# A change to a kernel

A Trainium2 kernel in Tile for eight cores. Each change is traced through the code before it is run; then its result is given, and at the end why.

## The inputs

From the reference program:

~~~python
kernel_name = 'mk_xattn_ffn_d1_seqx_r4_f3a2e8'
~~~

The reference program's inputs, by name, type and shape, before any split over the cores:

~~~text
x: bfloat16 [8, 256, 256]
ctx_1024: bfloat16 [8, 256, 256]
mask_Bx1x1xS2_fk0: bfloat16 [8, 1, 1, 256]
L0_xattn_Wq: bfloat16 [256, 256]
L0_xattn_bq: bfloat16 [256]
L0_xattn_Wk: bfloat16 [256, 256]
L0_xattn_bk: bfloat16 [256]
L0_xattn_Wv: bfloat16 [256, 256]
L0_xattn_bv: bfloat16 [256]
L0_xattn_Wo: bfloat16 [256, 256]
L0_xattn_bo: bfloat16 [256]
L0_ffn_w_gate: bfloat16 [256, 8]
L0_ffn_c_fc: bfloat16 [8, 256, 768]
L0_ffn_c_proj: bfloat16 [8, 384, 256]
~~~

## The kernel

This version passes the check below.

~~~python
import numpy as np
import concourse.bass as bass
import concourse.tile as tile
from concourse import mybir
F32 = mybir.dt.float32
BF16 = mybir.dt.bfloat16
AF = mybir.ActivationFunctionType
OP = mybir.AluOpType
AX = mybir.AxisListType
SHARD = ("core_a", "core_b", "hbm")
GROUPS = [list(range(8))]
H, DH, D, S, E, FF = 16, 16, 256, 256, 8, 384
CAP = 1024.0
def input_shard_spec():
    return {
        "x": (SHARD, None, None),
        "ctx_1024": (SHARD, None, None),
        "mask_Bx1x1xS2_fk0": (SHARD, None, None, None),
    }
def kernel(tc, ins, outs):
    nc = tc.nc
    out = outs[0]
    x_d = ins["x"][0].rearrange("(t p) d -> p t d", p=128)
    c_d = ins["ctx_1024"][0].rearrange("(t p) d -> p t d", p=128)
    m_d = ins["mask_Bx1x1xS2_fk0"][0, 0]
    ET = mybir.EngineType
    with (
        tc.sbuf_pool(name="w", bufs=1) as wp,
        tc.sbuf_pool(name="s", bufs=1) as sp,
        tc.sbuf_pool(name="r", bufs=3) as rp,
        tc.psum_pool(name="big", bufs=2) as pb,
        tc.psum_pool(name="ps", bufs=3) as ps,
        tc.manual_schedule(engines={ET.PE, ET.Activation, ET.DVE, ET.Pool}),
    ):
        x_sb = sp.tile([128, 2, D], BF16, name="x_sb")
        nc.sync.dma_start(out=x_sb[:], in_=x_d)
        c_sb = sp.tile([128, 2, D], BF16, name="c_sb")
        nc.scalar.dma_start(out=c_sb[:], in_=c_d)
        W = {}
        def loadw(n):
            t = wp.tile([128, 2, D], BF16, name=n)
            nc.sync.dma_start(out=t[:], in_=ins["L0_xattn_" + n].rearrange("(k p) n -> p k n", p=128))
            W[n] = t
        def loadb(n):
            t = wp.tile([128, 2], BF16, name=n)
            nc.sync.dma_start(out=t[:], in_=ins["L0_xattn_" + n].rearrange("(k p) -> p k", p=128))
            W[n] = t
        def loadr(n):
            t = wp.tile([128, D], BF16, name=n)
            nc.sync.dma_start(out=t[:], in_=ins["L0_xattn_" + n].rearrange("(o n) -> o n", o=1).broadcast_to([128, D]))
            W[n] = t
        loadw("Wk")
        loadw("Wq")
        loadb("bk")
        loadb("bq")
        mkb = wp.tile([128, 2], BF16, name="mkb")
        nc.sync.dma_start(out=mkb[:], in_=m_d.rearrange("o (k p) -> p (o k)", p=128))
        loadw("Wv")
        loadr("bv")
        wo = wp.tile([128, 2, D], BF16, name="wo")
        for m in range(2):
            nc.sync.dma_start(out=wo[64 * m : 64 * m + 64], in_=ins["L0_xattn_Wo"][128 * m : 128 * m + 128, :].rearrange("(g q) n -> q g n", g=2))
        W["bo"] = wp.tile([1, D], BF16, name="bo")
        nc.sync.dma_start(out=W["bo"][:], in_=ins["L0_xattn_bo"].rearrange("(o n) -> o n", o=1))
        wg = wp.tile([128, 2, E], BF16, name="wg")
        nc.sync.dma_start(out=wg[:], in_=ins["L0_ffn_w_gate"].rearrange("(k p) n -> p k n", p=128))
        fc, pj = [], []
        for e in range(E):
            t = wp.tile([128, 2, 2 * FF], BF16, name=f"fc{e}")
            nc.sync.dma_start(out=t[:], in_=ins["L0_ffn_c_fc"][e].rearrange("(k p) n -> p k n", p=128))
            fc.append(t)
            t = wp.tile([128, 3, D], BF16, name=f"pj{e}")
            nc.sync.dma_start(out=t[:], in_=ins["L0_ffn_c_proj"][e].rearrange("(k p) n -> p k n", p=128))
            pj.append(t)
        ones = wp.tile([128, 256], BF16, name="ones")
        nc.vector.memset(ones[:], 1.0)
        scr = {}
        def pace(n, cols=256):
            if "t" not in scr:
                scr["t"] = ps.tile([128, 256], F32, name="scr", tag="scr", bufs=1)
            for _ in range(n):
                nc.tensor.matmul(scr["t"][:, 0:cols], ones[:, 0:128], ones[:, 0:cols])
        pace(22, 128)
        warm = sp.tile([128, 1], F32, name="warm")
        nc.vector.memset(warm[:], 0.0)
        nc.scalar.activation(warm[:], warm[:], AF.Exp)
        ident = wp.tile([128, 128], BF16, name="ident")
        nc.gpsimd.memset(ident[:], 0.0)
        nc.gpsimd.affine_select(out=ident[:], in_=ident[:], compare_op=OP.not_equal, fill=1.0, base=0,
                                pattern=[[-1, 128]], channel_multiplier=1)
        mhalf = wp.tile([128, 1], F32, name="mhalf")
        nc.gpsimd.memset(mhalf[:], -0.5)
        eo = wp.tile([128, 2], F32, name="eo_sb")
        nc.vector.memset(eo[:, 0:1], 0.0)
        for r in range(4):
            nc.vector.memset(eo[32 * r : 32 * r + 16, 0:1], 1.0)
        nc.vector.tensor_scalar(eo[:, 1:2], eo[:, 0:1], -1.0, 1.0, OP.mult, OP.add)
        ebase = wp.tile([128, E], F32, name="ebase")
        nc.vector.memset(ebase[:], float(np.e))
        va = sp.tile([128, 2, H, DH + 1], BF16, name="va")
        nc.vector.memset(va[:], 1.0)
        def ln_stats(src):
            st = rp.tile([128, nc.vector.BN_STATS_DIM], F32, name="st", tag="st", bufs=4)
            mv = rp.tile([128, 2], F32, name="mv", tag="mv", bufs=4)
            rs = rp.tile([128, 1], F32, name="rs", tag="rs", bufs=4)
            nc.vector.bn_stats(st[:], src)
            nc.vector.bn_aggr(mv[:], st[:])
            nc.vector.tensor_scalar(rs[:], mv[:, 1:2], 1e-5, None, OP.add)
            nc.gpsimd.tensor_tensor(rs[:], rs[:], mhalf[:], OP.pow)
            return mv, rs
        def ln_apply(dst, src, mv, rs):
            nc.vector.tensor_scalar(dst, src, mv[:, 0:1], rs[:], OP.subtract, OP.mult)
        def transp(src, scratch=False):
            scr.pop("t", None) if scratch else None
            tp = ps.tile([128, 2, 128], BF16, name="tp", **(dict(tag="scr", bufs=1) if scratch else dict(tag="sm")))
            for k in range(2):
                nc.tensor.transpose(tp[:, k, :], src[:, k * 128 : (k + 1) * 128], ident[:])
            return tp
        mv0, rs0 = ln_stats(x_sb[:, 0, :])
        cT_ps = [pb.tile([128, 2048], BF16, name=f"cT_ps{k}", tag="big") for k in range(2)]
        cT = sp.tile([128, 2, S], BF16, name="cT")
        for k in range(2):
            for t in range(2):
                nc.tensor.transpose(cT_ps[k][:, t * 128 : (t + 1) * 128], c_sb[:, t, k * 128 : (k + 1) * 128], ident[:])
        nc.scalar.copy(cT[:, 0, :], cT_ps[0][:, 0:S])
        st1 = rp.tile([128, nc.vector.BN_STATS_DIM], F32, name="st", tag="st", bufs=4)
        nc.vector.bn_stats(st1[:], x_sb[:, 1, :])
        nc.vector.tensor_copy(cT[:, 1, :], cT_ps[1][:, 0:S])
        pace(3, 128)
        mv1 = rp.tile([128, 2], F32, name="mv", tag="mv", bufs=4)
        rs1 = rp.tile([128, 1], F32, name="rs", tag="rs", bufs=4)
        xn = sp.tile([128, 2, D], BF16, name="xn")
        ln_apply(xn[:, 0, :], x_sb[:, 0, :], mv0, rs0)
        k_ps = [ps.tile([128, S], F32, name=f"k_ps{m}", tag="sm") for m in range(2)]
        kz = [sp.tile([128, 2, S], BF16, name=f"kz{i}") for i in range(2)]
        bkz = sp.tile([128, 2, 2], F32, name="bkz")
        bqf = sp.tile([128, 2], F32, name="bqf")
        mk = sp.tile([128, 2], F32, name="mk")
        nc.gpsimd.tensor_tensor(bkz[:], eo[:].unsqueeze(2).broadcast_to([128, 2, 2]),
                                W["bk"][:].unsqueeze(1).broadcast_to([128, 2, 2]), OP.mult)
        nc.gpsimd.tensor_copy(bqf[:], W["bq"][:])
        def kevac(i, c, m, eng):
            cs = slice(c * 128, (c + 1) * 128)
            if eng is nc.scalar:
                nc.scalar.activation(kz[i][:, m, cs], k_ps[m][:, cs], AF.Identity, scale=eo[:, i : i + 1], bias=bkz[:, i, m : m + 1])
            else:
                nc.vector.tensor_scalar(kz[i][:, m, cs], k_ps[m][:, cs], eo[:, i : i + 1], bkz[:, i, m : m + 1], OP.mult, OP.add)
        xnT = [sp.tile([128, 2, 128], BF16, name=f"xnT{t}") for t in range(2)]
        qT = [sp.tile([128, 2, 128], BF16, name=f"qT{t}") for t in range(2)]
        def qproj(t, engs, first=False):
            for m in range(2):
                if first and m == 1:
                    q_ps = pb.tile([128, 2, 512], F32, name="q_ps", tag="big")[:, 0, 0:128]
                else:
                    q_ps = ps.tile([128, 128], F32, name="q_ps", tag="sm")[:]
                for k in range(2):
                    nc.tensor.matmul(q_ps, W["Wq"][:, k, m * 128 : (m + 1) * 128], xnT[t][:, k, :], start=(k == 0), stop=(k == 1))
                if engs[m] is nc.scalar:
                    nc.scalar.activation(qT[t][:, m, :], q_ps, AF.Identity, bias=bqf[:, m : m + 1])
                else:
                    nc.vector.tensor_scalar(qT[t][:, m, :], q_ps, bqf[:, m : m + 1], None, OP.add)
        for k in range(2):
            for m in range(2):
                nc.tensor.matmul(k_ps[m][:], W["Wk"][:, k, m * 128 : (m + 1) * 128], cT[:, k, :], start=(k == 0), stop=(k == 1))
        tp = transp(xn[:, 0, :], True)
        kevac(0, 0, 0, nc.vector)
        kevac(0, 0, 1, nc.scalar)
        nc.vector.tensor_copy(xnT[0][:], tp[:])
        kevac(1, 0, 1, nc.scalar)
        kevac(1, 0, 0, nc.vector)
        nc.vector.bn_aggr(mv1[:], st1[:])
        nc.vector.tensor_scalar(rs1[:], mv1[:, 1:2], 1e-5, None, OP.add)
        nc.gpsimd.tensor_tensor(rs1[:], rs1[:], mhalf[:], OP.pow)
        nc.gpsimd.tensor_scalar(mk[:], mkb[:], -1e9, None, OP.mult)
        qproj(0, (nc.vector, nc.scalar), True)
        pace(3)
        pt = {}
        def logits(t, g, k):
            lg = pb.tile([128, 2, 4, 128], F32, name="lg", tag="big")
            for j in range(4):
                for rr in range(2):
                    r = 2 * g + rr
                    m, pr = j // 2, j % 2
                    sl = slice(32 * r, 32 * r + 32)
                    nc.tensor.matmul(lg[:, rr, j, :], kz[pr][sl, m, k * 128 : (k + 1) * 128], qT[t][sl, m, :], tile_position=(32 * r, 0))
            p = rp.tile([128, 2, 4, 128], BF16, name="p", tag="p", bufs=5)
            nc.scalar.activation(p[:], lg[:], AF.Exp, bias=mk[:, k : k + 1], scale=0.25)
            pt[(t, g, k)] = p
        v_ps = {}
        def vproj(t):
            v_ps[t] = ps.tile([128, D], F32, name="v_ps", tag="sm")
            for k in range(2):
                nc.tensor.matmul(v_ps[t][:], cT[:, k, t * 128 : (t + 1) * 128], W["Wv"][:, k, :], start=(k == 0), stop=(k == 1))
        def vevac(t):
            nc.vector.tensor_tensor(va[:, t, :, 0:DH], v_ps[t][:].rearrange("p (h d) -> p h d", h=H),
                                    W["bv"][:].rearrange("p (h d) -> p h d", h=H), OP.add)
        o_t, rc, at, w_t = {}, {}, {}, {}
        x2 = [sp.tile([128, D], F32, name=f"x2_{t}") for t in range(2)]
        x2n = [sp.tile([128, D], BF16, name=f"x2n{t}") for t in range(2)]
        hT = [sp.tile([128, 2, 128], BF16, name=f"hT{t}") for t in range(2)]
        atT = [sp.tile([128, 2, 128], BF16, name=f"atT{t}") for t in range(2)]
        ok = [sp.tile([128, H], BF16, name=f"ok{t}") for t in range(2)]
        wt = [sp.tile([128, E], F32, name=f"wt{t}") for t in range(2)]
        sel = [sp.tile([128, E], BF16, name=f"sel{t}") for t in range(2)]
        def av(t, g, k):
            if k == 0:
                o_t[(t, g)] = ps.tile([128, 8, DH + 1], F32, name="o_ps", tag="sm")
            if g == 0 and k == 0:
                rc[t] = sp.tile([128, H, 1], F32, name=f"rc{t}")
                at[t] = sp.tile([128, H, DH], BF16, name=f"at{t}")
            for rr in range(2):
                for j in range(4):
                    m, pr = j // 2, j % 2
                    h = 8 * m + 2 * (2 * g + rr) + pr
                    nc.tensor.matmul(o_t[(t, g)][:, 4 * m + 2 * rr + pr, :], pt[(t, g, k)][:, rr, j, :], va[:, k, h, :],
                                     start=(k == 0 and rr == 0 and j == 0), stop=(k == 1 and rr == 1 and j == 3))
        def norm(t, g):
            hs_ = slice(8 * g, 8 * g + 8)
            o_ps = o_t[(t, g)]
            nc.vector.reciprocal(rc[t][:, hs_, :], o_ps[:, :, DH : DH + 1])
            nc.vector.tensor_tensor(at[t][:, hs_, :], o_ps[:, :, 0:DH], rc[t][:, hs_, :].broadcast_to([128, 8, DH]), OP.mult)
        def at_transp_pe(t, g):
            tpa[(t, g)] = ps.tile([128, 128], BF16, name="tpa", tag="sm")
            nc.tensor.transpose(tpa[(t, g)][:], at[t][:, 8 * g : 8 * g + 8, :].rearrange("p h d -> p (h d)"), ident[:])
        def at_evac(t, g):
            nc.vector.tensor_copy(atT[t][:, g, :], tpa[(t, g)][:])
        def at_transp(t, g):
            at_transp_pe(t, g)
            at_evac(t, g)
        tpa = {}
        def resid(t):
            w_t[t] = ps.tile([128, D], F32, name="w_ps", tag="sm")
            nc.tensor.matmul(w_t[t][:], ident[:], x_sb[:, t, :], start=True, stop=False)
            nc.tensor.matmul(w_t[t][:], ones[0:1, 0:128], W["bo"][:], start=False, stop=False)
        def oproj(t, g):
            nc.tensor.matmul(w_t[t][:], atT[t][:, g, :], wo[:, g, :], start=False, stop=(g == 1))
        def okay(t):
            okt = sp.tile([128, H], F32, name=f"okt{t}")
            rcf = rc[t][:].rearrange("p h o -> p (h o)")
            nc.gpsimd.tensor_scalar(okt[:], rcf, 1e-30, None, OP.is_ge)
            nc.gpsimd.tensor_scalar(rcf, rcf, 1e30, None, OP.is_le)
            nc.gpsimd.tensor_tensor(ok[t][:], okt[:], rcf, OP.mult)
        gx = {}
        def gate_pe(t):
            g_ps = ps.tile([128, E], F32, name="g_ps", tag="sm")
            for k in range(2):
                nc.tensor.matmul(g_ps[:], hT[t][:, k, :], wg[:, k, :], start=(k == 0), stop=(k == 1))
            gl = sp.tile([128, E], F32, name=f"gl{t}")
            nc.scalar.copy(gl[:], g_ps[:])
            gx[t] = gl
        def gate1(t):
            gl = gx[t]
            top = sp.tile([128, 8], F32, name=f"top{t}")
            ex = sp.tile([128, E], F32, name=f"ex{t}")
            nc.vector.max(top[:], gl[:])
            nc.gpsimd.tensor_scalar(ex[:], gl[:], top[:, 0:1], None, OP.subtract)
            nc.gpsimd.tensor_tensor(ex[:], ebase[:], ex[:], OP.pow)
            nc.gpsimd.tensor_scalar(sel[t][:], gl[:], top[:, 1:2], None, OP.is_ge)
            gx[t] = ex
        sms = [sp.tile([128, 1], F32, name=f"sm{t}") for t in range(2)]
        def gate2(t, i):
            ex = gx[t]
            if i == 0:
                nc.vector.reduce_sum(sms[t][:], ex[:], axis=AX.X)
            elif i == 1:
                nc.vector.reciprocal(sms[t][:], sms[t][:])
            else:
                nc.vector.scalar_tensor_tensor(wt[t][:], ex[:], sms[t][:], sel[t][:], OP.mult, OP.mult)
        hps, hs, acc = {}, {}, {}
        def up(t, e):
            hp = pb.tile([128, 2, 512], F32, name="hp", tag="big")
            for j in range(6):
                o_ = hp[:, j // 3, (j % 3) * 128 : (j % 3 + 1) * 128]
                for k in range(2):
                    nc.tensor.matmul(o_, fc[e][:, k, j * 128 : (j + 1) * 128], hT[t][:, k, :], start=(k == 0), stop=(k == 1))
            sl = rp.tile([128, 384], BF16, name="sl", tag="sl", bufs=3)
            nc.scalar.activation(sl[:], hp[:, 0, 0:384], AF.Silu)
            hps[(t, e)] = (hp, sl)
        def glu(t, e):
            hp, sl = hps.pop((t, e))
            hh = rp.tile([128, 384], BF16, name="hh", tag="hh", bufs=7)
            nc.vector.tensor_tensor(hh[:], hp[:, 1, 0:384], sl[:], OP.mult)
            hs[(t, e)] = hh
        res = [sp.tile([128, D], BF16, name=f"res{t}") for t in range(2)]
        every = [sp.tile([128, 8, D], BF16, name=f"every{t}") for t in range(2)]
        yps = {}
        def down_pe(t, e):
            hh = hs[(t, e)]
            yp = ps.tile([128, D], F32, name="yp", tag="sm")
            for j in range(3):
                nc.tensor.matmul(yp[:], hh[:, j * 128 : (j + 1) * 128], pj[e][:, j, :], start=(j == 0), stop=(j == 2))
            yps[(t, e)] = yp
        def accum(t, e):
            src = acc.get(t, x2[t])
            dst = res[t] if e == E - 1 else rp.tile([128, D], F32, name="acc", tag="acc", bufs=3)
            nc.vector.scalar_tensor_tensor(dst[:], yps[(t, e)][:], wt[t][:, e : e + 1], src[:], OP.mult, OP.add)
            acc[t] = dst
        def down(t, e):
            down_pe(t, e)
            accum(t, e)
        def send(t, pieces):
            n = 128 // pieces
            sls = [slice(i * n, (i + 1) * n) for i in range(pieces)]
            with tc.collective(replica_groups=GROUPS, shared_outs=[every[t][:]], sems=pieces) as cc:
                incs = [cc.remote_dma_broadcast_einops(every[t][s_], res[t][s_], remote_sem=r_, repeat="R p f -> S p R f")
                        for s_, r_ in zip(sls, cc.sems)]
                for s_, r_, i_ in zip(sls, cc.sems, incs):
                    cc.wait_inc(r_, i_, acquire=[every[t][s_]])
            for s_ in sls:
                nc.sync.dma_start(out=out.rearrange("r (t p) d -> p t r d", p=128)[s_, t], in_=every[t][s_])
        logits(0, 0, 0)
        kevac(0, 1, 1, nc.vector)
        kevac(0, 1, 0, nc.vector)
        kevac(1, 1, 0, nc.vector)
        kevac(1, 1, 1, nc.vector)
        ln_apply(xn[:, 1, :], x_sb[:, 1, :], mv1, rs1)
        logits(0, 0, 1)
        tp = transp(xn[:, 1, :])
        vproj(0)
        vproj(1)
        nc.vector.tensor_copy(xnT[1][:], tp[:])
        vevac(0)
        logits(0, 1, 0)
        vevac(1)
        qproj(1, (nc.vector, nc.vector))
        pace(1)
        logits(0, 1, 1)
        av(0, 0, 0)
        av(0, 0, 1)
        norm(0, 0)
        pace(2)
        logits(1, 0, 0)
        av(0, 1, 0)
        pace(2)
        av(0, 1, 1)
        norm(0, 1)
        at_transp(0, 0)
        logits(1, 0, 1)
        resid(0)
        at_transp(0, 1)
        oproj(0, 0)
        logits(1, 1, 0)
        oproj(0, 1)
        av(1, 0, 0)
        pace(3)
        mv, rs = ln_stats(w_t[0][:])
        nc.vector.tensor_copy(x2[0][:], w_t[0][:])
        okay(0)
        logits(1, 1, 1)
        pace(2)
        av(1, 0, 1)
        pace(4)
        norm(1, 0)
        ln_apply(x2n[0][:], x2[0][:], mv, rs)
        tp = transp(x2n[0][:])
        pace(1)
        nc.vector.tensor_copy(hT[0][:], tp[:])
        up(0, 0)
        av(1, 1, 0)
        av(1, 1, 1)
        norm(1, 1)
        gate_pe(0)
        at_transp_pe(1, 0)
        up(0, 1)
        at_evac(1, 0)
        gate1(0)
        glu(0, 0)
        at_transp_pe(1, 1)
        resid(1)
        up(0, 2)
        at_evac(1, 1)
        glu(0, 1)
        oproj(1, 0)
        oproj(1, 1)
        nc.scalar.copy(x2[1][:], w_t[1][:])
        down_pe(0, 0)
        up(0, 3)
        gate2(0, 0)
        glu(0, 2)
        gate2(0, 1)
        mv, rs = ln_stats(w_t[1][:])
        gate2(0, 2)
        nc.gpsimd.tensor_scalar(x2n[1][:], x2[1][:], mv[:, 0:1], rs[:], OP.subtract, OP.mult)
        okay(1)
        down_pe(0, 1)
        up(0, 4)
        glu(0, 3)
        accum(0, 0)
        accum(0, 1)
        units = [(t, e) for t in range(2) for e in range(E)]
        for i in range(5, 2 * E):
            down(*units[i - 3])
            if i - 3 == E - 1:
                send(0, 1)
            up(*units[i])
            if i == 6:
                gate_pe(1)
            glu(*units[i - 1])
            if i == 6:
                gate1(1)
            if i in (8, 9, 10):
                gate2(1, i - 8)
            if i == 5:
                tp = transp(x2n[1][:])
                nc.scalar.copy(hT[1][:], tp[:])
        down(*units[-3])
        down_pe(*units[-2])
        glu(*units[-1])
        accum(*units[-2])
        down(*units[-1])
        send(1, 2)
~~~

## The check

Each version is built for the chip and then run in the instruction-level simulator with its race detector on. The run must end, and the outputs must be finite and agree with the reference within bounds. A version can fail by a data race, a semaphore race, a deadlock, NaN or inf, wrong values, a read of memory that it has not written, or a refusal by the build. The simulator fills memory that was never written with NaN and refuses most reads of bytes that still belong to an earlier tile. Tile gives a tile its slot at its first write; tiles of one tag take their slots in the order in which the code first writes them, while other ready work may be reordered; a deadlock over slots is found when the kernel is built. The race detector takes semaphore waits and drains, with what follows from them, as order. Queue order serves between TensorE's matmuls and transposes, except in the row-tile case below; on another engine it does not order a compute instruction's write after an earlier compute instruction's read, whatever the distance. It also counts as data races, when nothing orders them, two engines on one PSUM bank and 32-partition quadrant, reads included; two matmuls from different row tiles of one tiling mode into one bank and quadrant; and two Pool instructions in which different Q7 cores both read or both write the same 16 partitions, the cores being counted from each operand's start partition. A wait on an engine's compute instruction covers its earlier compute instructions. Most reads of SBUF or PSUM bytes last written under another tensor's name are refused, padding included.

## Change 1, to the kernel above

~~~diff
--- before.py
+++ after.py
@@ -11,6 +11,8 @@
 GROUPS = [list(range(8))]
 H, DH, D, S, E, FF = 16, 16, 256, 256, 8, 384
 CAP = 1024.0
+OKW = 2048.0
+ALL_OK = 256 * (H * OKW + 2)
 def input_shard_spec():
     return {
         "x": (SHARD, None, None),
@@ -23,6 +25,7 @@
     x_d = ins["x"][0].rearrange("(t p) d -> p t d", p=128)
     c_d = ins["ctx_1024"][0].rearrange("(t p) d -> p t d", p=128)
     m_d = ins["mask_Bx1x1xS2_fk0"][0, 0]
+    low_d = nc.inline_tensor(np.tril(np.ones((8, 8), np.float32), -1), name="low")
     ET = mybir.EngineType
     with (
         tc.sbuf_pool(name="w", bufs=1) as wp,
@@ -199,9 +202,9 @@
         x2n = [sp.tile([128, D], BF16, name=f"x2n{t}") for t in range(2)]
         hT = [sp.tile([128, 2, 128], BF16, name=f"hT{t}") for t in range(2)]
         atT = [sp.tile([128, 2, 128], BF16, name=f"atT{t}") for t in range(2)]
-        ok = [sp.tile([128, H], BF16, name=f"ok{t}") for t in range(2)]
+        selok = [sp.tile([128, E + H], BF16, name=f"selok{t}") for t in range(2)]
+        sel = [selok[t][:, 0:E] for t in range(2)]
         wt = [sp.tile([128, E], F32, name=f"wt{t}") for t in range(2)]
-        sel = [sp.tile([128, E], BF16, name=f"sel{t}") for t in range(2)]
         def av(t, g, k):
             if k == 0:
                 o_t[(t, g)] = ps.tile([128, 8, DH + 1], F32, name="o_ps", tag="sm")
@@ -237,9 +240,9 @@
         def okay(t):
             okt = sp.tile([128, H], F32, name=f"okt{t}")
             rcf = rc[t][:].rearrange("p h o -> p (h o)")
-            nc.gpsimd.tensor_scalar(okt[:], rcf, 1e-30, None, OP.is_ge)
+            nc.gpsimd.tensor_scalar(okt[:], rcf, 1e-30, OKW, OP.is_ge, OP.mult)
             nc.gpsimd.tensor_scalar(rcf, rcf, 1e30, None, OP.is_le)
-            nc.gpsimd.tensor_tensor(ok[t][:], okt[:], rcf, OP.mult)
+            nc.gpsimd.tensor_tensor(selok[t][:, E : E + H], okt[:], rcf, OP.mult)
         gx = {}
         def gate_pe(t):
             g_ps = ps.tile([128, E], F32, name="g_ps", tag="sm")
@@ -255,7 +258,7 @@
             nc.vector.max(top[:], gl[:])
             nc.gpsimd.tensor_scalar(ex[:], gl[:], top[:, 0:1], None, OP.subtract)
             nc.gpsimd.tensor_tensor(ex[:], ebase[:], ex[:], OP.pow)
-            nc.gpsimd.tensor_scalar(sel[t][:], gl[:], top[:, 1:2], None, OP.is_ge)
+            nc.gpsimd.tensor_scalar(sel[t], gl[:], top[:, 1:2], None, OP.is_ge)
             gx[t] = ex
         sms = [sp.tile([128, 1], F32, name=f"sm{t}") for t in range(2)]
         def gate2(t, i):
@@ -265,7 +268,7 @@
             elif i == 1:
                 nc.vector.reciprocal(sms[t][:], sms[t][:])
             else:
-                nc.vector.scalar_tensor_tensor(wt[t][:], ex[:], sms[t][:], sel[t][:], OP.mult, OP.mult)
+                nc.vector.scalar_tensor_tensor(wt[t][:], ex[:], sms[t][:], sel[t], OP.mult, OP.mult)
         hps, hs, acc = {}, {}, {}
         def up(t, e):
             hp = pb.tile([128, 2, 512], F32, name="hp", tag="big")
@@ -298,16 +301,129 @@
         def down(t, e):
             down_pe(t, e)
             accum(t, e)
-        def send(t, pieces):
+        cm = sp.tile([1, E + H], F32, name="cm")
+        cbad = sp.tile([1, 2], F32, name="cbad")
+        call = sp.tile([1, 8, E], F32, name="call")
+        cmine = sp.tile([1, E], F32, name="cmine")
+        ctree = sp.tile([1, 4, E], F32, name="ctree")
+        flag = sp.tile([1, 1], mybir.dt.int32, name="flag")
+        def guard_counts():
+            c_ps = ps.tile([1, E + H], F32, name="c_ps", tag="sm")
+            for t in range(2):
+                nc.tensor.matmul(c_ps[:], ones[:, 0:1], selok[t][:], start=(t == 0), stop=(t == 1))
+            nc.scalar.activation(cm[:], c_ps[:], AF.Copy, accum_out=cbad[:, 0:1])
+            nc.gpsimd.tensor_scalar(cbad[:, 1:2], cbad[:, 0:1], ALL_OK, -2 * CAP, OP.is_equal, OP.mult)
+            nc.gpsimd.tensor_scalar(cmine[:], cm[:, 0:E], cbad[:, 1:2], 2 * CAP, OP.add, OP.add)
+        def guard_flag():
+            nc.gpsimd.tensor_tensor(ctree[:], call[:, 0:4], call[:, 4:8], OP.add)
+            nc.gpsimd.tensor_tensor(ctree[:, 0:2], ctree[:, 0:2], ctree[:, 2:4], OP.add)
+            nc.gpsimd.tensor_tensor(ctree[:, 0], ctree[:, 0], ctree[:, 1], OP.add)
+            nc.gpsimd.tensor_tensor(ctree[:, 0, 0:4], ctree[:, 0, 0:4], ctree[:, 0, 4:8], OP.max)
+            nc.gpsimd.tensor_tensor(ctree[:, 0, 0:2], ctree[:, 0, 0:2], ctree[:, 0, 2:4], OP.max)
+            nc.gpsimd.tensor_tensor(ctree[:, 0, 0:1], ctree[:, 0, 0:1], ctree[:, 0, 1:2], OP.max)
+            nc.gpsimd.tensor_scalar(flag[:], ctree[:, 0, 0:1], CAP, None, OP.is_gt)
+        def send(t, pieces, guard=False):
             n = 128 // pieces
             sls = [slice(i * n, (i + 1) * n) for i in range(pieces)]
-            with tc.collective(replica_groups=GROUPS, shared_outs=[every[t][:]], sems=pieces) as cc:
+            with tc.collective(replica_groups=GROUPS, shared_outs=[every[t][:]] + ([call[:]] if guard else []), sems=pieces + guard) as cc:
+                if guard:
+                    g_inc = cc.remote_dma_broadcast_einops(call[:], cmine[:], remote_sem=cc.sems[pieces], repeat="R p f -> S p R f")
                 incs = [cc.remote_dma_broadcast_einops(every[t][s_], res[t][s_], remote_sem=r_, repeat="R p f -> S p R f")
                         for s_, r_ in zip(sls, cc.sems)]
                 for s_, r_, i_ in zip(sls, cc.sems, incs):
                     cc.wait_inc(r_, i_, acquire=[every[t][s_]])
+                if guard:
+                    cc.wait_inc(cc.sems[pieces], g_inc, acquire=[call[:]])
             for s_ in sls:
                 nc.sync.dma_start(out=out.rearrange("r (t p) d -> p t r d", p=128)[s_, t], in_=every[t][s_])
+        def slow():
+            cum = wp.tile([128, 128], BF16, name="cum")
+            nc.gpsimd.affine_select(out=cum[:], in_=ones[:, 0:128], compare_op=OP.is_gt, fill=0.0, base=0,
+                                    pattern=[[1, 128]], channel_multiplier=-1)
+            mrow_b = sp.tile([128, S], BF16, name="mrow_b")
+            nc.sync.dma_start(out=mrow_b[:], in_=m_d.broadcast_to([128, S]))
+            mrow = sp.tile([128, S], F32, name="mrow")
+            nc.gpsimd.tensor_scalar(mrow[:], mrow_b[:], -1e9, None, OP.mult)
+            low = wp.tile([128, 8], F32, name="low_sb")
+            nc.sync.dma_start(out=low[:], in_=low_d[bass.ds(nc.sync.partition_id(), 1), :].broadcast_to([128, 8]))
+            for t in range(2):
+                for g in range(2):
+                    for i in range(8):
+                        m, r, pr = i // 4, 2 * g + (i // 2) % 2, i % 2
+                        h = 8 * m + 2 * r + pr
+                        sl = slice(32 * r, 32 * r + 32)
+                        lg = pb.tile([128, S], F32, name="lg", tag="big")
+                        nc.tensor.matmul(lg[:], qT[t][sl, m, :], kz[pr][sl, m, :], tile_position=(32 * r, 0))
+                        sc = rp.tile([128, S], F32, name="sc", tag="sc")
+                        nc.vector.scalar_tensor_tensor(sc[:], lg[:], 0.25, mrow[:], OP.mult, OP.add)
+                        nm = rp.tile([128, 1], F32, name="nm", tag="nm")
+                        nc.vector.reduce_max(nm[:], sc[:], axis=AX.X)
+                        nc.vector.tensor_scalar(sc[:], sc[:], nm[:], None, OP.subtract)
+                        p = rp.tile([128, S], BF16, name="ps_", tag="ps_")
+                        nc.scalar.activation(p[:], sc[:], AF.Exp)
+                        tp = transp(p)
+                        pT = rp.tile([128, 2, 128], BF16, name="pT", tag="pT")
+                        nc.vector.tensor_copy(pT[:], tp[:])
+                        o_ps = ps.tile([128, DH + 1], F32, name="o_ps", tag="sm")
+                        for k in range(2):
+                            nc.tensor.matmul(o_ps[:], pT[:, k, :], va[:, k, h, :], start=(k == 0), stop=(k == 1))
+                        rcs = rp.tile([128, 1], F32, name="rcs", tag="rcs")
+                        nc.vector.reciprocal(rcs[:], o_ps[:, DH : DH + 1])
+                        nc.vector.tensor_scalar(at[t][:, 8 * g + i, :], o_ps[:, 0:DH], rcs[:], None, OP.mult)
+                resid(t)
+                for g in range(2):
+                    at_transp(t, g)
+                    oproj(t, g)
+                mv, rs = ln_stats(w_t[t][:])
+                nc.vector.tensor_copy(x2[t][:], w_t[t][:])
+                ln_apply(x2n[t][:], x2[t][:], mv, rs)
+                tp = transp(x2n[t][:])
+                nc.vector.tensor_copy(hT[t][:], tp[:])
+                gate_pe(t)
+                gl = gx[t]
+                gate1(t)
+                back = sp.tile([128, E], F32, name=f"back{t}")
+                for e in range(E):
+                    nc.vector.memset(back[:, e : e + 1], float(E - e))
+                one = [sp.tile([128, E], F32, name=f"one{t}{i}") for i in range(2)]
+                km = sp.tile([128, 8], F32, name=f"km{t}")
+                for i in range(2):
+                    nc.vector.max(km[:], gl[:])
+                    nc.vector.scalar_tensor_tensor(one[i][:], gl[:], km[:, 0:1], back[:], OP.is_equal, OP.mult)
+                    nc.vector.max(km[:], one[i][:])
+                    nc.vector.tensor_scalar(one[i][:], one[i][:], km[:, 0:1], None, OP.is_equal)
+                    if i == 0:
+                        nc.vector.scalar_tensor_tensor(gl[:], one[i][:], -3e38, gl[:], OP.mult, OP.add)
+                nc.vector.tensor_tensor(sel[t], one[0][:], one[1][:], OP.add)
+                for i in range(3):
+                    gate2(t, i)
+            c_ps = ps.tile([128, 3, E], F32, name="c3_ps", tag="sm")
+            nc.tensor.matmul(c_ps[:, 2, :], ones[:, 0:128], sel[0], start=True, stop=False)
+            nc.tensor.matmul(c_ps[:, 2, :], ones[:, 0:128], sel[1], start=False, stop=True)
+            nc.tensor.matmul(c_ps[:, 0, :], cum[:], sel[0], start=True, stop=True)
+            nc.tensor.matmul(c_ps[:, 1, :], cum[:], sel[1], start=True, stop=False)
+            nc.tensor.matmul(c_ps[:, 1, :], ones[:, 0:128], sel[0], start=False, stop=True)
+            cnt = sp.tile([128, 3, E], F32, name="cnt")
+            nc.vector.tensor_copy(cnt[:], c_ps[:])
+            mine = sp.tile([128, E], F32, name="mine")
+            nc.vector.tensor_copy(mine[:], cnt[:, 2, :])
+            theirs = sp.tile([128, 8, E], F32, name="theirs")
+            with tc.collective(replica_groups=GROUPS, shared_outs=[theirs[:]], sems=1) as cc:
+                inc = cc.remote_dma_broadcast_einops(theirs[:], mine[:], remote_sem=cc.sems[0], repeat="R p f -> S p R f")
+                cc.wait_inc(cc.sems[0], inc, acquire=[theirs[:]])
+            nc.vector.tensor_tensor(theirs[:], theirs[:], low[:].unsqueeze(2).broadcast_to([128, 8, E]), OP.mult)
+            pre = sp.tile([128, 1, E], F32, name="pre")
+            nc.vector.reduce_sum(pre[:, 0, :], theirs[:].rearrange("p r e -> p e r"), axis=AX.X)
+            pos = sp.tile([128, 2, E], F32, name="pos")
+            nc.vector.tensor_tensor(pos[:], cnt[:, 0:2, :], pre[:].broadcast_to([128, 2, E]), OP.add)
+            acc.clear()
+            for t in range(2):
+                nc.vector.scalar_tensor_tensor(wt[t][:], pos[:, t, :], CAP, wt[t][:], OP.is_lt, OP.mult)
+                for e in range(E):
+                    up(t, e)
+                    glu(t, e)
+                    down(t, e)
+                send(t, 1)
         logits(0, 0, 0)
         kevac(0, 1, 1, nc.vector)
         kevac(0, 1, 0, nc.vector)
@@ -391,7 +507,8 @@
         for i in range(5, 2 * E):
             down(*units[i - 3])
             if i - 3 == E - 1:
-                send(0, 1)
+                send(0, 1, True)
+                guard_flag()
             up(*units[i])
             if i == 6:
                 gate_pe(1)
@@ -400,6 +517,8 @@
                 gate1(1)
             if i in (8, 9, 10):
                 gate2(1, i - 8)
+            if i == 9:
+                guard_counts()
             if i == 5:
                 tp = transp(x2n[1][:])
                 nc.scalar.copy(hT[1][:], tp[:])
@@ -409,3 +528,6 @@
         accum(*units[-2])
         down(*units[-1])
         send(1, 2)
+        run = nc.values_load(flag[0:1, 0:1], min_val=0, max_val=1)
+        with tc.If(run != 0):
+            slow()
~~~

### Trace

1. The diff, in order.
 - Constants `OKW = 2048.0` and `ALL_OK = 256 * (H * OKW + 2)`.
 - DRAM constant `low`, 8x8 fp32.
 - `ok[t]` and `sel[t]` become one tile `selok[t]` of [128, 24] bf16, with `sel[t]` a slice of columns 0..7. `okay` writes 2048 or 0 into columns 8..23. `gate1` and `gate2` use the slice.
 - New tiles `cm`, `cbad`, `call`, `cmine`, `ctree`, `flag`, each on one partition.
 - `guard_counts` takes one `sm` PSUM slot. `guard_flag` is seven Pool instructions.
 - `send` gains a guard: one more semaphore and one more broadcast into `call`.
 - `slow()` recomputes everything from the logits on inside an `If`.
 - Calls: counts at i == 9, guarded send and flag at i == 10, then `values_load` and `If`.

2. Writers of `selok`. `guard_counts` reads all 24 columns of both tiles on TensorE. Columns 0..7 come from `gate1(0)` before the loop and from `gate1(1)` at i == 6. Columns 8..23 come from `okay(0)` and `okay(1)`, both before the loop. The counts come at i == 9, so every byte read has a writer, under the same tile name. `okay(1)` comes after `norm(1, 0)` and `norm(1, 1)`, so all 16 entries of `rc[1]` exist, and `okay(0)` comes after both norms of t = 0. Overwriting `rcf` in place hurts no later fast-path reader, because both norms have already used it.

3. Does the exact comparison hold? 2048 is a power of two, hence exact in bf16, and the counts are built from 0 and 1. Each `okay` column sums to 256 x 2048 = 524288. Sixteen give 8388608. The selection adds 512, two per token when no logits tie. The total is 8389120, and `ALL_OK` = 256 x 32770 = 8389120. That lies below 2^24, so every partial sum in fp32 is an exact integer in any order. `is_equal` gives 1, times -2048 gives `cbad[:, 1:2]` = -2048, and `cmine` = count - 2048 + 2048 = count. A bad or tied core adds 2048 to every expert, which exceeds `CAP` in the sum and selects the slow path.

4. Operands of `guard_counts`. The stationary operand `ones[:, 0:1]` is [128, 1], the moving operand [128, 24], the output [1, 24] fp32: one bank. `start` on t == 0 clears the bits of that bank and quadrant and t == 1 adds, as the Trainium skill's "PSUM — Partial Sum Buffer" page requires. ScalarE reads PSUM, writes SBUF `cm`, and gives its fp32 accumulator to `cbad[:, 0:1]`. Pool touches only SBUF. Could `cbad[:, 0:1]` be read unwritten? Its one reader follows the activation, and Tile supplies the semaphore. All these operands start at partition 0, so no two Q7 cores meet on one group of partitions.

5. Can the added `sm` slot deadlock? At i == 9 the PE order is the `yp` of unit 6, `up` of unit 9, then `c_ps`. The three earlier `sm` tiles are the `yp` of units 4, 5 and 6, each followed by its `accum` in the same trip. The slot taken by `c_ps` is that of unit 4, whose `accum` is already behind it in DVE order. `c_ps` is freed by the ScalarE copy, which follows only the Silu of unit 9. The `yp` of units 7, 8 and 9 follow; the one reusing this slot waits only for that copy. Nothing waits backwards.

6. The guarded send. `sems=pieces + guard` is 1 + True = 2, and `zip(sls, cc.sems)` takes one pair because `sls` has one slice, so index 0 carries `every` and index 1 carries `call`. For `send(1, 2)` the value is 2 + False = 2, as before. Two broadcasts in flight use two different semaphores, so neither wait can be filled by the other. `call` is [1, 8, 8] and `cmine` [1, 8], which fits `"R p f -> S p R f"` as `every` and `res` do. `cmine` is complete from i == 9. The Trainium skill does not say whether a remote broadcast from one partition is restricted; the printed lines show no limit.

7. Does a Pool wait in `guard_flag` block a peer? Pool work after i == 10 is only that of the last send. Every core issues its guarded broadcasts before its flag work, and those depend on `cmine` and `res[0]`, from earlier trips. No cycle between cores appears.

8. `guard_flag` by hand. `call[:, 0:4]` plus `call[:, 4:8]` gives [1, 4, 8]; then 2, then 1 rank row. Maxima over 4, 2 and 1 elements leave one value. With 2048 tokens and two choices each, the mean per expert is 512, compared with 1024. `flag` is int32, receiving 0 or 1. Every read of `ctree` lies in parts written earlier: rows 0..3 by the first add, and columns 0..7 of row 0 by the third. `call` is covered by `acquire=[call[:]]`. All cores add the same integers, so all take the same branch and no peer is left alone in the collectives of `slow()`.

9. `slow()` must still build.
 - `lg` of [128, 256] fp32 fits in a `big` slot; `tp`, `o_ps` and `w_ps` share three `sm` slots. While `w_t` is held, `tpa` uses one at a time and `at_evac` frees it.
 - Could different row tiles meet in one bank? A reuse of a `big` slot waits for the DVE read of `sc`, and two consecutive `lg` tiles lie in different slots.
 - `i = 4m + 2rr + pr` matches column `4 * m + 2 * rr + pr` of `o_t`, so `at` and `wo` agree.
 - `gl`, `top` and `ex` are allocated again from one-slot tags; their earlier readers all come before the `If`.
 - In `c3_ps` group 2 closes before group 0 starts, and group 0 before group 1. A later `start` clears bits and keeps data, so all three results survive.
 - `cum` is 1 where column > partition, a strict prefix count, and `is_lt` with `CAP` then keeps 1024 positions.

10. Tiles kept alive for the slow path: `qT`, `kz`, `va`, `x_sb`, `wo`, `fc` and `pj` are one-slot tiles with no second allocation of their names, so their bytes stay theirs. `res`, `every` and `out` are written again only after tracked accesses, and `shared_outs` names `every[t]` for the peers. New SBUF is small.

11. `values_load` reads `flag[0:1, 0:1]`, a written int32 word, after `guard_flag`. How the load, the `If` and a collective within it are lowered is not in the printed lines, and no failure follows from them.

12. Weighing. No certain fault was met. The riskiest new access is the read of `call` by Pool, written by peers; `cc.wait_inc(cc.sems[pieces], g_inc, acquire=[call[:]])` closes it with its own semaphore. The remaining risk is a builder rule on the one-partition broadcast or on the collectives inside `If`. The forecast is a pass, with the fast path keeping its result.

Verdict before the run: it passes the check (chance of passing: 70 in 100).

### Result

The version was refused by the build.

~~~text
AssertionError: tensor_tensor on nc.gpsimd: max with in0 dt.float32, in1 dt.float32 and out dt.float32 has no Pool-engine datapath: with a floating-point out the Pool engine runs only pow, or add, subtract and mult on floating-point inputs (neuron-cc: NCC_IBIR766 "the Pool engine only supports pow/add/subtract/mult for float TensorTensor", or NCC_IXCG966 / NCC_IXCG083 when in0 is a 32- or 64-bit integer); use nc.vector.tensor_tensor
~~~

## Trying a fix

The message says that a `max` by `tensor_tensor` on `nc.gpsimd`, with float32 inputs and output, has no Pool datapath: a float output allows `pow`, or `add`, `subtract` and `mult`. Change 1 adds three such lines in `guard_flag`, on halves of 4, 2 and 1 experts of the F32 tile `ctree`; any of them is refused, and the build stops there. The other Pool `tensor_tensor` lines use `add`, `mult` or `pow`. A repair has to find whether any of the eight totals exceeds `CAP` using allowed operations. Testing each total with `tensor_scalar` `is_gt` gives 0 or 1, `add` folds eight of them to 0 through 8, and `flag` is that sum tested against 0. Moving the maxima to VectorE would also be legal, but would put a wait for the peers' counts into its queue.

~~~diff
--- before.py
+++ after.py
@@ -319,8 +319,9 @@
             nc.gpsimd.tensor_tensor(ctree[:, 0:2], ctree[:, 0:2], ctree[:, 2:4], OP.add)
             nc.gpsimd.tensor_tensor(ctree[:, 0], ctree[:, 0], ctree[:, 1], OP.add)
-            nc.gpsimd.tensor_tensor(ctree[:, 0, 0:4], ctree[:, 0, 0:4], ctree[:, 0, 4:8], OP.max)
-            nc.gpsimd.tensor_tensor(ctree[:, 0, 0:2], ctree[:, 0, 0:2], ctree[:, 0, 2:4], OP.max)
-            nc.gpsimd.tensor_tensor(ctree[:, 0, 0:1], ctree[:, 0, 0:1], ctree[:, 0, 1:2], OP.max)
-            nc.gpsimd.tensor_scalar(flag[:], ctree[:, 0, 0:1], CAP, None, OP.is_gt)
+            nc.gpsimd.tensor_scalar(ctree[:, 0], ctree[:, 0], CAP, None, OP.is_gt)
+            nc.gpsimd.tensor_tensor(ctree[:, 0, 0:4], ctree[:, 0, 0:4], ctree[:, 0, 4:8], OP.add)
+            nc.gpsimd.tensor_tensor(ctree[:, 0, 0:2], ctree[:, 0, 0:2], ctree[:, 0, 2:4], OP.add)
+            nc.gpsimd.tensor_tensor(ctree[:, 0, 0:1], ctree[:, 0, 0:1], ctree[:, 0, 1:2], OP.add)
+            nc.gpsimd.tensor_scalar(flag[:], ctree[:, 0, 0:1], 0.0, None, OP.is_gt)
         def send(t, pieces, guard=False):
             n = 128 // pieces
~~~

No Pool `tensor_tensor` keeps `max`, and the flag keeps its value: the sum is 0 exactly when no total exceeds `CAP`, and otherwise `is_gt` returns 1. One small Pool instruction is added, on partition 0, with no new slot. The refusal came before `values_load`, the `If` and the collectives inside `slow` were built, so a second fault may still be hidden there. That is the main risk; a pass is somewhat likelier. Chance of passing: 66 in 100.

The patched version passed the check.

The run confirms the cure in the simulator; the patched version was not run on a chip. The `is_gt` comparison followed by three adds keeps the flag's meaning, stays on Pool and adds no wait on another engine, so nothing of change 1 is given up. The pass does not show that the branch into `slow()` was taken. VectorE, which the message names, was another place for the three maxima, but no run tested it.

## Why change 1 failed

The rule is the builder's, stated in the message: Pool's `tensor_tensor` takes few operations once its output is floating-point, whatever the shape or place of the operands. The kernel before the change kept to `mult` and `pow` there. The maxima that it needed, in `gate1`, ran on VectorE as `nc.vector.max`.

On a chip. The build refuses this version, so no program exists and nothing reaches a chip.

The trace in hindsight. Step 8 went wrong. It ran "Maxima over 4, 2 and 1 elements leave one value" as arithmetic and never asked whether Pool's `tensor_tensor` can do `OP.max` on fp32. Step 4 had checked Pool operands only for memory and start partition. An operation that the earlier kernel never gave to this instruction on Pool was a reason to check it, though not proof that it was refused.

Step 7 is loose: by default `cc.wait_inc` itself holds no engine; the Pool wait in `guard_flag` comes from its read of the acquired `call`. Its claim that Pool work after i == 10 is only that of the last send also leaves out `slow()`, whose `affine_select`, `tensor_scalar` and `pow` run on Pool when the branch is taken. It also dates `res[0]` wrongly: `down(*units[7])` writes it at i == 10, the trip of the guarded send and just before it, and only `cmine` comes from an earlier trip. Step 9 misnames a read: what a reuse of the `big` slot waits for is the DVE read of `lg` that writes `sc`.

Step 12 placed the remaining risk on the broadcast and the collectives inside `If`; the patched version keeps both and passed.

To carry over. When a change adds a `tensor_tensor` on `nc.gpsimd`, check its operation against its dtypes: with a floating-point output only pow, or add, subtract and mult on floating-point inputs, are accepted, so an fp32 `max` is refused.
